# A change to a kernel

A Trainium2 kernel in Tile. Each change is traced through the code before it is run; then its result is given, and at the end why.

## The inputs

The reference program's inputs, by name, type and shape:

~~~text
L0_attn_x: float32 [4, 1024, 1024]
L0_attn_Wq: float32 [1024, 1024]
L0_attn_Wv: float32 [1024, 1024]
L0_attn_Wg: float32 [1024, 1024]
L0_attn_Wo: float32 [1024, 1024]
L0_attn_beta: float32 [16]
L0_attn_ln_g: float32 [1024]
L0_attn_ln_b: float32 [1024]
L0_ffn_router_w: float32 [64, 1024]
L0_ffn_w1: float32 [64, 384, 1024]
L0_ffn_v1: float32 [64, 384, 1024]
L0_ffn_w2: float32 [64, 384, 1024]
~~~

## The kernel

This version passes the check below.

~~~python
from contextlib import ExitStack
import concourse.bass as bass
import concourse.tile as tile
from concourse import mybir
from concourse._compat import with_exitstack
from concourse.masks import make_identity
F32 = mybir.dt.float32
I32 = mybir.dt.int32
AF = mybir.ActivationFunctionType
ALU = mybir.AluOpType
AX = mybir.AxisListType
PSUM = bass.MemoryType.PSUM
DRAM = bass.MemoryType.DRAM
P = 128
B, S, D = 4, 1024, 1024
NTOK = B * S
KD = D // P
KH = KD // 2
SH = S // 2
NM = SH // P
E, K, F, C = 64, 8, 384, 128
KF = F // P
ROW = D + E
NROW = NTOK + C
EPS = 1e-5
EXP_MIN = -87.3
TAKEN = -1.0e30
NSLOT = 7
BLOCKS = ((0, 0), (1, 0), (1, 1), (0, 1))
def left_sums(eng, t):
    eng.tensor_tensor(t[:, 4], t[:, 3], t[:, 2], ALU.add)
    eng.tensor_tensor(t[:, 5], t[:, 4], t[:, 0], ALU.subtract)
    eng.tensor_tensor(t[:, 3], t[:, 0], t[:, 3], ALU.subtract)
    eng.tensor_tensor(t[:, 6], t[:, 1], t[:, 5], ALU.subtract)
def right_sums(eng, blocks, new):
    t3 = blocks["T3"] = new("T3")
    eng.tensor_tensor(t3, blocks["B22"], blocks["B12"], ALU.subtract)
    t1 = blocks["T1"] = blocks.pop("B12")
    eng.tensor_tensor(t1, t1, blocks["B11"], ALU.subtract)
    t2 = blocks["T2"] = new("T2")
    eng.tensor_tensor(t2, blocks["B22"], t1, ALU.subtract)
    t4 = blocks["T4"] = new("T4")
    eng.tensor_tensor(t4, blocks["B21"], t2, ALU.subtract)
def product(nc, psum, pool, lhs, blocks, c11, c12, c22, name):
    def acc(ps, slot, right, start, stop):
        for k in range(KH):
            nc.tensor.matmul(
                ps,
                lhsT=lhs[:, slot, k, :],
                rhs=blocks[right][:, k, :],
                start=start and k == 0,
                stop=stop and k == KH - 1,
                skip_group_check=True,
            )
    def copied(ps, part):
        t = pool.tile([P, SH], F32, tag="sc", name=f"sc{part}_{name}")
        nc.scalar.copy(t, ps)
        return t
    a = psum.tile([P, SH], F32, tag="a", name=f"pa_{name}")
    acc(a, 0, "B11", True, True)
    s1 = copied(a, 1)
    b = psum.tile([P, SH], F32, tag="b", name=f"pb_{name}")
    acc(b, 1, "B21", True, True)
    nc.vector.tensor_tensor(c11, b, s1, ALU.add)
    c = psum.tile([P, SH], F32, tag="c", name=f"pc_{name}")
    acc(c, 4, "T1", True, True)
    s5 = copied(c, 5)
    acc(a, 5, "T2", False, True)
    s2 = copied(a, 2)
    acc(c, 6, "B22", False, True)
    nc.vector.tensor_tensor(c12, c, s2, ALU.add)
    acc(a, 3, "T3", False, True)
    nc.vector.tensor_tensor(c22, a, s5, ALU.add)
    acc(a, 2, "T4", False, True)
    return a
@with_exitstack
def kernel_body(
    ctx: ExitStack,
    tc: tile.TileContext,
    x: bass.AP,
    wq: bass.AP,
    wv: bass.AP,
    wg: bass.AP,
    wo: bass.AP,
    beta: bass.AP,
    ln_g: bass.AP,
    ln_b: bass.AP,
    router: bass.AP,
    w1: bass.AP,
    v1: bass.AP,
    w2: bass.AP,
    out: bass.AP,
):
    nc = tc.nc
    const = ctx.enter_context(tc.tile_pool(name="const", bufs=1))
    dram = ctx.enter_context(tc.tile_pool(name="dram", bufs=1, space=DRAM))
    rows = dram.tile([NROW, ROW], F32, name="rows")
    gated = dram.tile([B, NM, P, 4, KH, P], F32, name="gated")
    wsum = dram.tile([3, NM, P, NSLOT, KH, P], F32, name="wsum")
    ident = const.tile([P, P], F32, name="ident")
    make_identity(nc, ident)
    idx = const.tile([P, E], I32, name="idx")
    attn_and_routing(
        tc, const, ident, rows, gated, wsum, idx, x, (wv, wq, wg), beta, ln_g, ln_b, router, out
    )
    experts_and_output(tc, ident, rows, gated, idx, wo, w1, v1, w2, out)
@with_exitstack
def attn_and_routing(
    ctx, tc, const, ident, rows, gated, wsum, idx, x, wvqg, beta, ln_g, ln_b, router, out
):
    nc = tc.nc
    xpool = ctx.enter_context(tc.tile_pool(name="x", bufs=4))
    quarter = ctx.enter_context(tc.tile_pool(name="quarter", bufs=8))
    wpool = ctx.enter_context(tc.tile_pool(name="attn_w", bufs=2))
    one = ctx.enter_context(tc.tile_pool(name="one", bufs=1))
    line = ctx.enter_context(tc.tile_pool(name="line", bufs=5))
    scratch = ctx.enter_context(tc.tile_pool(name="scratch", bufs=4))
    small = ctx.enter_context(tc.tile_pool(name="small", bufs=2))
    ps_p = ctx.enter_context(tc.tile_pool(name="ps_p", bufs=2, space=PSUM))
    ps_t = ctx.enter_context(tc.tile_pool(name="ps_t", bufs=1, space=PSUM))
    ps_r = ctx.enter_context(tc.tile_pool(name="ps_r", bufs=1, space=PSUM))
    lam = one.tile([P, KD], F32, name="lam")
    nc.scalar.dma_start(out=lam, in_=beta)
    nc.scalar.activation(lam, lam, AF.Sigmoid)
    g_sb = one.tile([P, KD], F32, name="g_sb")
    nc.scalar.dma_start(out=g_sb, in_=ln_g)
    b_sb = one.tile([P, KD], F32, name="b_sb")
    nc.scalar.dma_start(out=b_sb, in_=ln_b)
    r_sb = one.tile([P, KD, E], F32, name="r_sb")
    nc.scalar.dma_start(out=r_sb, in_=router)
    eps = one.tile([P, 1], F32, name="eps")
    nc.gpsimd.memset(eps, EPS)
    mean_w = one.tile([P, P], F32, name="mean_w")
    nc.gpsimd.memset(mean_w, 1.0 / D)
    zero = line.tile([P, D], F32, tag="line", name="zero")
    nc.vector.memset(zero, 0.0)
    nc.gpsimd.dma_start(out=rows[NTOK:NROW, 0:D], in_=zero)
    nc.gpsimd.dma_start(out=rows[NTOK:NROW, D:ROW], in_=zero[:, 0:E])
    nc.gpsimd.dma_start(out=out[NTOK:NROW, :], in_=zero)
    key_i = line.tile([E, S], I32, tag="line", name="key_i")
    nc.gpsimd.iota(key_i, pattern=[[-B, S]], base=0, channel_multiplier=0)
    key0 = one.tile([E, S], F32, name="key0")
    nc.vector.tensor_copy(key0, key_i)
    best = one.tile([E, C], F32, name="best")
    nc.vector.memset(best, 0.0)
    quarters = {}
    sels = {}
    def prep(b, h):
        blocks = quarters.setdefault(b, {})
        xs = []
        mv = small.tile([P, NM, 2], F32, tag="mv", name=f"mv_{b}_{h}")
        for j in range(NM):
            t = xpool.tile([P, D], F32, tag="x", name=f"x_{b}_{h}_{j}")
            r0 = b * S + h * SH + j * P
            nc.sync.dma_start(out=t, in_=x[r0 : r0 + P, :])
            st = small.tile([P, 2, 6], F32, tag="st", name=f"st_{b}_{h}_{j}")
            for i in range(2):
                nc.vector.bn_stats(st[:, i, :], t[:, i * 512 : (i + 1) * 512])
            nc.vector.bn_aggr(mv[:, j, :], st)
            xs.append(t)
        rs = small.tile([P, NM], F32, tag="rs", name=f"rs_{b}_{h}")
        nc.scalar.activation(rs, mv[:, :, 1], AF.Sqrt, bias=eps)
        nc.vector.reciprocal(rs, rs)
        for i in range(2):
            blocks[f"B{i + 1}{h + 1}"] = quarter.tile(
                [P, KH, SH], F32, tag="quarter", name=f"xT_{b}_{h}_{i}"
            )
        for j, t in enumerate(xs):
            nc.vector.tensor_scalar(
                t, t, mv[:, j, 0:1], rs[:, j : j + 1], ALU.subtract, ALU.mult
            )
            r0 = b * S + h * SH + j * P
            nc.gpsimd.dma_start(out=rows[r0 : r0 + P, 0:D], in_=t)
            for i in range(2):
                pt = ps_t.tile([P, KH, P], F32, tag="t", name=f"pt_{b}_{h}_{j}_{i}")
                for k in range(KH):
                    c = i * KH + k
                    nc.tensor.transpose(pt[:, k, :], t[:, c * P : (c + 1) * P], ident)
                nc.scalar.copy(blocks[f"B{i + 1}{h + 1}"][:, :, j * P : (j + 1) * P], pt)
    def route(b, h):
        blocks = quarters[b]
        lg = ps_r.tile([P, NM, E], F32, tag="r", name=f"lg_{b}_{h}")
        for i in range(2):
            for j in range(NM):
                for k in range(KH):
                    nc.tensor.matmul(
                        lg[:, j, :],
                        lhsT=blocks[f"B{i + 1}{h + 1}"][:, k, j * P : (j + 1) * P],
                        rhs=r_sb[:, i * KH + k, :],
                        start=(i == 0 and j == 0 and k == 0),
                        stop=(i == 1 and j == NM - 1 and k == KH - 1),
                        skip_group_check=True,
                    )
        wide = [P, NM, E]
        mx = small.tile([P, NM], F32, tag="mx", name=f"mx_{b}_{h}")
        nc.vector.tensor_reduce(mx, lg, AX.X, ALU.max)
        sh = small.tile(wide, F32, tag="sh", name=f"sh_{b}_{h}")
        nc.vector.tensor_tensor(sh, lg, mx.unsqueeze(2).to_broadcast(wide), ALU.subtract)
        nc.vector.tensor_scalar(sh, sh, EXP_MIN, None, ALU.max)
        sel = small.tile(wide, F32, tag="sel", name=f"sel_{b}_{h}")
        for j in range(NM):
            top = small.tile([P, K], F32, tag="top", name=f"top_{b}_{h}_{j}")
            nc.vector.max(top, sh[:, j, :])
            nc.vector.match_replace(sel[:, j, :], top, sh[:, j, :], TAKEN)
        nc.vector.tensor_tensor(sel, sel, sh, ALU.is_lt)
        nc.scalar.activation(sh, sh, AF.Exp)
        nc.vector.tensor_tensor(sh, sh, sel, ALU.mult)
        sm = small.tile([P, NM], F32, tag="sm", name=f"sm_{b}_{h}")
        nc.vector.tensor_reduce(sm, sh, AX.X, ALU.add)
        nc.vector.reciprocal(sm, sm)
        nc.vector.tensor_tensor(sh, sh, sm.unsqueeze(2).to_broadcast(wide), ALU.mult)
        r0 = b * S + h * SH
        nc.gpsimd.dma_start(
            out=rows[r0 : r0 + SH, D:ROW].rearrange("(j p) e -> p j e", p=P), in_=sh
        )
        sels[b, h] = sel
    def take(b):
        cur = one.tile([E, C + S], F32, tag="cur", name=f"cur_{b}")
        for h in range(2):
            sT = ps_r.tile([E, SH], F32, tag="r", name=f"sT_{b}_{h}")
            for j in range(NM):
                nc.tensor.transpose(
                    sT[:, j * P : (j + 1) * P], sels[b, h][:, j, :], ident
                )
            cols = slice(h * SH, (h + 1) * SH)
            nc.vector.scalar_tensor_tensor(
                cur[:, C + h * SH : C + (h + 1) * SH],
                key0[:, cols],
                float(NTOK - b),
                sT,
                ALU.add,
                ALU.mult,
            )
        nc.vector.tensor_copy(cur[:, 0:C], best)
        for r in range(C // 8):
            eight = best[:, r * 8 : r * 8 + 8]
            nc.vector.max(eight, cur)
            if r < C // 8 - 1:
                nc.vector.match_replace(cur, eight, cur, 0.0)
    def sums(b):
        right_sums(
            nc.vector,
            quarters[b],
            lambda n: quarter.tile([P, KH, SH], F32, tag="quarter", name=f"x{n}_{b}"),
        )
    def load_block(to, w, i, c0, n):
        nc.sync.dma_start(
            out=to,
            in_=w[i * SH : (i + 1) * SH, c0 : c0 + n].rearrange("(k p) n -> p k n", p=P),
        )
    def weights(b, w, m):
        t = wpool.tile([P, NSLOT, KH, P], F32, tag="w", name=f"w_{b}_{w}_{m}")
        if b == 0:
            for slot, (i, o) in enumerate(BLOCKS):
                load_block(t[:, slot], wvqg[w], i, o * SH + m * P, P)
            left_sums(nc.gpsimd, t)
            nc.sync.dma_start(out=wsum[w, m], in_=t)
        else:
            nc.sync.dma_start(out=t, in_=wsum[w, m])
        return t
    H0, H1 = slice(0, SH), slice(SH, S)
    def states(b, m):
        lo = line.tile([P, S], F32, tag="line", name=f"lo_{b}_{m}")
        hi = line.tile([P, S], F32, tag="line", name=f"hi_{b}_{m}")
        c21 = product(
            nc, ps_p, scratch, weights(b, 0, m), quarters[b],
            lo[:, H0], lo[:, H1], hi[:, H1], f"v_{b}_{m}",
        )
        def scan(to, of, c, initial):
            decay = lam[:, c : c + 1].to_broadcast([P, to.shape[-1]])
            nc.vector.tensor_tensor_scan(to, decay, of, initial, ALU.mult, ALU.add)
        scan(lo, lo, m, 0.0)
        scan(hi[:, H0], c21, m + KH, 0.0)
        scan(hi[:, H1], hi[:, H1], m + KH, hi[:, SH - 1 : SH])
        return lo, hi
    for h in range(2):
        prep(0, h)
        route(0, h)
    sums(0)
    for b in range(B):
        nc.sync.dma_start(out=out[b * S : (b + 1) * S, :], in_=x[b * S : (b + 1) * S, :])
        y = one.tile([P, KD, S], F32, tag="y", name=f"y_{b}")
        shift = one.tile([P, S], F32, tag="shift", name=f"shift_{b}")
        sum1 = one.tile([P, S], F32, tag="sum1", name=f"sum1_{b}")
        sum2 = one.tile([P, S], F32, tag="sum2", name=f"sum2_{b}")
        def all_channels(t, h, name):
            ps = ps_r.tile([P, SH], F32, tag="r", name=name)
            nc.tensor.matmul(
                ps, lhsT=mean_w, rhs=t[:, h * SH : (h + 1) * SH], start=True, stop=True
            )
            return ps
        for m in range(NM):
            lo, hi = states(b, m)
            c21 = product(
                nc, ps_p, scratch, weights(b, 1, m), quarters[b],
                y[:, m, H0], y[:, m, H1], y[:, m + KH, H1], f"q_{b}_{m}",
            )
            nc.vector.tensor_tensor(y[:, m + KH, H0], c21, hi[:, H0], ALU.mult)
            nc.vector.tensor_tensor(y[:, m, :], y[:, m, :], lo, ALU.mult)
            nc.vector.tensor_tensor(y[:, m + KH, H1], y[:, m + KH, H1], hi[:, H1], ALU.mult)
            if m == 0:
                nc.gpsimd.tensor_tensor(sum1, y[:, 0, :], y[:, KH, :], ALU.add)
                for h, cols in enumerate((H0, H1)):
                    ps = all_channels(sum1, h, f"sh_{b}_{h}")
                    nc.scalar.activation(shift[:, cols], ps, AF.Copy, scale=float(NM))
            for i, c in enumerate((m, m + KH)):
                nc.vector.tensor_tensor(y[:, c, :], y[:, c, :], shift, ALU.subtract)
                sq = line.tile([P, S], F32, tag="line", name=f"sq_{b}_{c}")
                if m == 0 and i == 0:
                    nc.scalar.activation(sum2, y[:, c, :], AF.Square)
                    continue
                nc.scalar.activation(sq, y[:, c, :], AF.Square)
                nc.gpsimd.tensor_tensor(sum2, sum2, sq, ALU.add)
                nc.gpsimd.tensor_tensor(
                    sum1, y[:, 0, :] if m == 0 else sum1, y[:, c, :], ALU.add
                )
            if m == 0 and b + 1 < B:
                prep(b + 1, 0)
                route(b + 1, 0)
        mean = one.tile([P, S], F32, tag="shift", name=f"mean_{b}")
        rstd = one.tile([P, S], F32, tag="rstd", name=f"rstd_{b}")
        for h, cols in enumerate((H0, H1)):
            ps = all_channels(sum1, h, f"mean_{b}_{h}")
            nc.scalar.copy(mean[:, cols], ps)
        nc.scalar.activation(rstd, mean, AF.Square)
        for h, cols in enumerate((H0, H1)):
            ps = all_channels(sum2, h, f"var_{b}_{h}")
            nc.vector.tensor_tensor(rstd[:, cols], ps, rstd[:, cols], ALU.subtract)
        nc.scalar.activation(rstd, rstd, AF.Sqrt, bias=eps)
        nc.vector.reciprocal(rstd, rstd)
        for m in range(NM):
            if m == NM - 1 and b + 1 < B:
                prep(b + 1, 1)
                route(b + 1, 1)
                sums(b + 1)
            lo = line.tile([P, S], F32, tag="line", name=f"glo_{b}_{m}")
            hi = line.tile([P, S], F32, tag="line", name=f"ghi_{b}_{m}")
            c21 = product(
                nc, ps_p, scratch, weights(b, 2, m), quarters[b],
                lo[:, H0], lo[:, H1], hi[:, H1], f"g_{b}_{m}",
            )
            nc.scalar.activation(hi[:, H0], c21, AF.Silu)
            nc.scalar.activation(lo, lo, AF.Silu)
            nc.scalar.activation(hi[:, H1], hi[:, H1], AF.Silu)
            for i, (c, gate) in enumerate(((m, lo), (m + KH, hi))):
                yc = y[:, c, :]
                nc.vector.tensor_tensor(yc, yc, mean, ALU.subtract)
                nc.vector.scalar_tensor_tensor(
                    yc, yc, g_sb[:, c : c + 1], rstd, ALU.mult, ALU.mult
                )
                nc.vector.scalar_tensor_tensor(
                    yc, yc, b_sb[:, c : c + 1], gate, ALU.add, ALU.mult
                )
                for h in range(2):
                    slot = (0, 1)[i] if h == 0 else (3, 2)[i]
                    nc.gpsimd.dma_start(
                        out=gated[b, :, :, slot, m, :].rearrange("u p j -> p u j"),
                        in_=yc[:, h * SH : (h + 1) * SH].rearrange("p (u j) -> p u j", u=NM),
                    )
        take(b)
    kT = ps_r.tile([P, E], F32, tag="r", name="kT")
    nc.tensor.transpose(kT, best, ident[0:E, 0:E])
    spare_i = small.tile([P, 1], I32, tag="spare_i", name="spare_i")
    nc.gpsimd.iota(spare_i, pattern=[[0, 1]], base=NTOK - NTOK // B, channel_multiplier=1)
    spare = small.tile([P, 1], F32, tag="spare", name="spare")
    nc.vector.tensor_copy(spare, spare_i)
    t_i = small.tile([P, E], I32, tag="t_i", name="t_i")
    nc.vector.tensor_scalar(t_i, kT, -1.0, float(NTOK), ALU.mult, ALU.add)
    b_i = small.tile([P, E], I32, tag="b_i", name="b_i")
    nc.vector.tensor_scalar(b_i, t_i, B - 1, 10, ALU.bitwise_and, ALU.logical_shift_left)
    s_i = small.tile([P, E], I32, tag="s_i", name="s_i")
    nc.vector.tensor_scalar(s_i, t_i, 2, None, ALU.logical_shift_right)
    r_f = small.tile([P, E], F32, tag="r_f", name="r_f")
    nc.vector.tensor_tensor(r_f, b_i, s_i, ALU.add)
    empty = small.tile([P, E], F32, tag="empty", name="empty")
    nc.vector.tensor_scalar(empty, kT, 0.0, spare, ALU.is_equal, ALU.mult)
    nc.vector.tensor_tensor(idx, r_f, empty, ALU.add)
@with_exitstack
def experts_and_output(ctx, tc, ident, rows, gated, idx, wo, w1, v1, w2, out):
    nc = tc.nc
    wpool = ctx.enter_context(tc.tile_pool(name="exp_w", bufs=6))
    opool = ctx.enter_context(tc.tile_pool(name="out_w", bufs=1))
    ypool = ctx.enter_context(tc.tile_pool(name="gated", bufs=2))
    xpool = ctx.enter_context(tc.tile_pool(name="xg", bufs=2))
    work = ctx.enter_context(tc.tile_pool(name="work", bufs=2))
    scratch = ctx.enter_context(tc.tile_pool(name="o_scratch", bufs=4))
    ps_p = ctx.enter_context(tc.tile_pool(name="ps_o", bufs=1, space=PSUM))
    ps_t = ctx.enter_context(tc.tile_pool(name="ps_et", bufs=1, space=PSUM))
    ps_h = ctx.enter_context(tc.tile_pool(name="ps_eh", bufs=1, space=PSUM))
    ps_y = ctx.enter_context(tc.tile_pool(name="ps_ey", bufs=2, space=PSUM))
    def load(e):
        ts = []
        for n, w in (("w1", w1), ("v1", v1), ("w2", w2)):
            t = wpool.tile([P, KD * F], F32, tag="w", name=f"{n}_{e}")
            nc.sync.dma_start(out=t, in_=w[e])
            ts.append(t)
        return [
            t.rearrange("p (k f) -> p k f", k=k) for t, k in zip(ts, (KD, KD, KF))
        ]
    def gather(e):
        xg = xpool.tile([P, ROW], F32, tag="xg", name=f"xg_{e}")
        nc.gpsimd.indirect_dma_start(
            out=xg,
            out_offset=None,
            in_=rows,
            in_offset=bass.IndirectOffsetOnAxis(ap=idx[:, e : e + 1], axis=0),
        )
        wt = work.tile([P, 1], F32, tag="wt", name=f"wt_{e}")
        nc.gpsimd.tensor_copy(wt, xg[:, D + e : D + e + 1])
        return xg, wt
    def turned(e, xg):
        xT = work.tile([P, KD, P], F32, tag="xgT", name=f"xgT_{e}")
        for h in range(2):
            pt = ps_t.tile([P, 4, P], F32, tag="t", name=f"ept_{e}_{h}")
            for q in range(4):
                k = h * 4 + q
                nc.tensor.transpose(pt[:, q, :], xg[:, k * P : (k + 1) * P], ident)
            nc.scalar.copy(xT[:, h * 4 : h * 4 + 4, :], pt)
        return xT
    def hidden(e, xT, t1, tv):
        ph = []
        for n, w in enumerate((t1, tv)):
            ps = ps_h.tile([P, F], F32, tag=f"h{n}", name=f"h{n}_{e}")
            for k in range(KD):
                nc.tensor.matmul(
                    ps, lhsT=xT[:, k, :], rhs=w[:, k, :], start=(k == 0), stop=(k == KD - 1)
                )
            ph.append(ps)
        act = work.tile([P, F], F32, tag="act", name=f"act_{e}")
        nc.scalar.activation(act, ph[0], AF.Silu)
        nc.vector.tensor_tensor(act, act, ph[1], ALU.mult)
        return act
    def output(e, wt, act, t2):
        hT = work.tile([P, KF, P], F32, tag="hT", name=f"hT_{e}")
        pt = ps_t.tile([P, KF, P], F32, tag="t", name=f"hpt_{e}")
        for j in range(KF):
            nc.tensor.transpose(pt[:, j, :], act[:, j * P : (j + 1) * P], ident)
        nc.vector.tensor_copy(hT, pt)
        ys = xpool.tile([P, D], F32, tag="ys", name=f"ys_{e}")
        for h in range(2):
            cols = slice(h * 512, (h + 1) * 512)
            ps = ps_y.tile([P, 512], F32, tag="y", name=f"y_{e}_{h}")
            for j in range(KF):
                nc.tensor.matmul(
                    ps, lhsT=hT[:, j, :], rhs=t2[:, j, cols], start=(j == 0), stop=(j == KF - 1)
                )
            nc.vector.tensor_scalar(ys[:, cols], ps, wt, None, ALU.mult)
        nc.gpsimd.indirect_dma_start(
            out=out,
            out_offset=bass.IndirectOffsetOnAxis(ap=idx[:, e : e + 1], axis=0),
            in_=ys,
            in_offset=None,
            compute_op=ALU.add,
        )
    wo_b = {}
    def wo_block(name):
        return opool.tile([P, KH, SH], F32, tag=f"wo_{name}", name=f"wo_{name}")
    def load_block(to, w, i, c0, n):
        nc.sync.dma_start(
            out=to,
            in_=w[i * SH : (i + 1) * SH, c0 : c0 + n].rearrange("(k p) n -> p k n", p=P),
        )
    def load_wo():
        for name, (i, o) in zip(("B11", "B21", "B22", "B12"), BLOCKS):
            wo_b[name] = wo_block(name)
            load_block(wo_b[name], wo, i, o * SH, SH)
        right_sums(nc.vector, wo_b, wo_block)
    def load_gated(u):
        t = ypool.tile([P, NSLOT, KH, P], F32, tag="gated", name=f"gated_{u}")
        nc.sync.dma_start(out=t[:, 0:4], in_=gated[u // NM, u % NM])
        return t
    def project(u, t):
        b, m = u // NM, u % NM
        left_sums(nc.vector, t)
        lo = xpool.tile([P, D], F32, tag="o", name=f"olo_{u}")
        hi = xpool.tile([P, D], F32, tag="o", name=f"ohi_{u}")
        c21 = product(
            nc, ps_p, scratch, t, wo_b, lo[:, 0:SH], lo[:, SH:D], hi[:, SH:D], f"o_{u}"
        )
        nc.scalar.copy(hi[:, 0:SH], c21)
        for h, o in enumerate((lo, hi)):
            r0 = b * S + h * SH + m * P
            nc.gpsimd.dma_start(out=out[r0 : r0 + P, :], in_=o, accum_op=ALU.add)
    loaded, gathered = {}, {}
    def fetch(e):
        if e < E:
            loaded[e], gathered[e] = load(e), gather(e)
    units = B * NM
    per = E // units
    fetch(0)
    load_wo()
    y_next = load_gated(0)
    fetch(1)
    turn = turned(0, gathered[0][0])
    before = None
    for e in range(E):
        act = hidden(e, turn, loaded[e][0], loaded[e][1])
        fetch(e + 2)
        if e + 1 < E:
            turn = turned(e + 1, gathered[e + 1][0])
        if before is not None:
            output(*before)
        before = (e, gathered.pop(e)[1], act, loaded.pop(e)[2])
        if e % per == per - 1:
            u = e // per
            t, y_next = y_next, load_gated(u + 1) if u + 1 < units else None
            project(u, t)
    output(*before)
def kernel(**inputs):
    import numpy as np
    import concourse.bacc as bacc
    from concourse.bass_utils import run_bass_kernel_spmd
    a = {name: np.asarray(v) for name, v in inputs.items()}
    def channels(v):
        return v.reshape(KD, P).T
    def up(w):
        return w.reshape(E, F, KD, P).transpose(0, 3, 2, 1).reshape(E, P, KD * F)
    beta = a["L0_attn_beta"]
    given = {
        "x": a["L0_attn_x"].reshape(NTOK, D),
        "wq": a["L0_attn_Wq"],
        "wv": a["L0_attn_Wv"],
        "wg": a["L0_attn_Wg"],
        "wo": a["L0_attn_Wo"],
        "beta": channels(np.repeat(beta, D // beta.shape[0])),
        "ln_g": channels(a["L0_attn_ln_g"]),
        "ln_b": channels(a["L0_attn_ln_b"]),
        "router": a["L0_ffn_router_w"].reshape(E, KD, P).transpose(2, 1, 0),
        "w1": up(a["L0_ffn_w1"]),
        "v1": up(a["L0_ffn_v1"]),
        "w2": a["L0_ffn_w2"].reshape(E, KF, P, D).transpose(0, 2, 1, 3).reshape(E, P, KF * D),
    }
    nc = bacc.Bacc("TRN2", target_bir_lowering=False, num_devices=1)
    arrays, args = {}, []
    for name, v in given.items():
        v = np.ascontiguousarray(v)
        arrays[f"in_{name}_dram"] = v
        args.append(
            nc.dram_tensor(
                f"in_{name}_dram", v.shape, mybir.dt.from_np(v.dtype), kind="ExternalInput"
            ).ap()
        )
    args.append(nc.dram_tensor("out_0_dram", (NROW, D), F32, kind="ExternalOutput").ap())
    with tile.TileContext(nc) as tc:
        kernel_body(tc, *args)
    r = run_bass_kernel_spmd(nc, [arrays], core_ids=[0])
    return r.results[0]["out_0_dram"][0:NTOK].reshape(B, S, D)
~~~

## The check

Each version is built for the chip and then run in the instruction-level simulator with its race detector on. The run must end, and the outputs must be finite and agree with the reference within bounds. A version can fail by a data race, a semaphore race, a deadlock, NaN or inf, wrong values, a read of memory that it has not written, or a refusal by the build. The simulator fills memory that was never written with NaN and refuses most reads of bytes that still belong to an earlier tile. Tile gives a tile its slot at its first write; tiles of one tag take their slots in the order in which the code first writes them, while other ready work may be reordered; a deadlock over slots is found when the kernel is built.

## Change 1, to the kernel above

~~~diff
--- before.py
+++ after.py
@@ -41,7 +41,7 @@
     eng.tensor_tensor(t2, blocks["B22"], t1, ALU.subtract)
     t4 = blocks["T4"] = new("T4")
     eng.tensor_tensor(t4, blocks["B21"], t2, ALU.subtract)
-def product(nc, psum, pool, lhs, blocks, c11, c12, c22, name):
+def product(nc, psum, pool, lhs, blocks, c11, c12, c22, then, before, name):
     def acc(ps, slot, right, start, stop):
         for k in range(KH):
             nc.tensor.matmul(
@@ -61,6 +61,8 @@
     s1 = copied(a, 1)
     b = psum.tile([P, SH], F32, tag="b", name=f"pb_{name}")
     acc(b, 1, "B21", True, True)
+    if before is not None:
+        before()
     nc.vector.tensor_tensor(c11, b, s1, ALU.add)
     c = psum.tile([P, SH], F32, tag="c", name=f"pc_{name}")
     acc(c, 4, "T1", True, True)
@@ -71,8 +73,10 @@
     nc.vector.tensor_tensor(c12, c, s2, ALU.add)
     acc(a, 3, "T3", False, True)
     nc.vector.tensor_tensor(c22, a, s5, ALU.add)
-    acc(a, 2, "T4", False, True)
-    return a
+    def rest():
+        acc(a, 2, "T4", False, True)
+        then(a)
+    return rest
 @with_exitstack
 def kernel_body(
     ctx: ExitStack,
@@ -110,7 +114,7 @@
 ):
     nc = tc.nc
     xpool = ctx.enter_context(tc.tile_pool(name="x", bufs=4))
-    quarter = ctx.enter_context(tc.tile_pool(name="quarter", bufs=8))
+    quarter = ctx.enter_context(tc.tile_pool(name="quarter", bufs=9))
     wpool = ctx.enter_context(tc.tile_pool(name="attn_w", bufs=2))
     one = ctx.enter_context(tc.tile_pool(name="one", bufs=1))
     line = ctx.enter_context(tc.tile_pool(name="line", bufs=5))
@@ -194,7 +198,7 @@
         wide = [P, NM, E]
         mx = small.tile([P, NM], F32, tag="mx", name=f"mx_{b}_{h}")
         nc.vector.tensor_reduce(mx, lg, AX.X, ALU.max)
-        sh = small.tile(wide, F32, tag="sh", name=f"sh_{b}_{h}")
+        sh = one.tile(wide, F32, tag="sh", name=f"sh_{b}_{h}")
         nc.vector.tensor_tensor(sh, lg, mx.unsqueeze(2).to_broadcast(wide), ALU.subtract)
         nc.vector.tensor_scalar(sh, sh, EXP_MIN, None, ALU.max)
         sel = small.tile(wide, F32, tag="sel", name=f"sel_{b}_{h}")
@@ -237,6 +241,8 @@
             nc.vector.max(eight, cur)
             if r < C // 8 - 1:
                 nc.vector.match_replace(cur, eight, cur, 0.0)
+            if r % 2 == 1:
+                yield
     def sums(b):
         right_sums(
             nc.vector,
@@ -259,24 +265,14 @@
             nc.sync.dma_start(out=t, in_=wsum[w, m])
         return t
     H0, H1 = slice(0, SH), slice(SH, S)
-    def states(b, m):
-        lo = line.tile([P, S], F32, tag="line", name=f"lo_{b}_{m}")
-        hi = line.tile([P, S], F32, tag="line", name=f"hi_{b}_{m}")
-        c21 = product(
-            nc, ps_p, scratch, weights(b, 0, m), quarters[b],
-            lo[:, H0], lo[:, H1], hi[:, H1], f"v_{b}_{m}",
-        )
-        def scan(to, of, c, initial):
-            decay = lam[:, c : c + 1].to_broadcast([P, to.shape[-1]])
-            nc.vector.tensor_tensor_scan(to, decay, of, initial, ALU.mult, ALU.add)
-        scan(lo, lo, m, 0.0)
-        scan(hi[:, H0], c21, m + KH, 0.0)
-        scan(hi[:, H1], hi[:, H1], m + KH, hi[:, SH - 1 : SH])
-        return lo, hi
+    def scan(to, of, c, initial):
+        decay = lam[:, c : c + 1].to_broadcast([P, to.shape[-1]])
+        nc.vector.tensor_tensor_scan(to, decay, of, initial, ALU.mult, ALU.add)
     for h in range(2):
         prep(0, h)
         route(0, h)
     sums(0)
+    left = None
     for b in range(B):
         nc.sync.dma_start(out=out[b * S : (b + 1) * S, :], in_=x[b * S : (b + 1) * S, :])
         y = one.tile([P, KD, S], F32, tag="y", name=f"y_{b}")
@@ -289,34 +285,80 @@
                 ps, lhsT=mean_w, rhs=t[:, h * SH : (h + 1) * SH], start=True, stop=True
             )
             return ps
+        def states(m, left):
+            lo = line.tile([P, S], F32, tag="line", name=f"lo_{b}_{m}")
+            hi = line.tile([P, S], F32, tag="line", name=f"hi_{b}_{m}")
+            def then(c21):
+                scan(lo, lo, m, 0.0)
+                scan(hi[:, H0], c21, m + KH, 0.0)
+                scan(hi[:, H1], hi[:, H1], m + KH, hi[:, SH - 1 : SH])
+            left = product(
+                nc, ps_p, scratch, weights(b, 0, m), quarters[b],
+                lo[:, H0], lo[:, H1], hi[:, H1], then, left, f"v_{b}_{m}",
+            )
+            return lo, hi, left
+        def queries(m, lo, hi, left):
+            def then(c21):
+                nc.vector.tensor_tensor(y[:, m + KH, H0], c21, hi[:, H0], ALU.mult)
+                nc.vector.tensor_tensor(y[:, m, :], y[:, m, :], lo, ALU.mult)
+                nc.vector.tensor_tensor(y[:, m + KH, H1], y[:, m + KH, H1], hi[:, H1], ALU.mult)
+                if m == 0:
+                    nc.gpsimd.tensor_tensor(sum1, y[:, 0, :], y[:, KH, :], ALU.add)
+                    for h, cols in enumerate((H0, H1)):
+                        ps = all_channels(sum1, h, f"sh_{b}_{h}")
+                        nc.scalar.activation(shift[:, cols], ps, AF.Copy, scale=float(NM))
+                for i, c in enumerate((m, m + KH)):
+                    nc.vector.tensor_tensor(y[:, c, :], y[:, c, :], shift, ALU.subtract)
+                    if m == 0 and i == 0:
+                        nc.scalar.activation(sum2, y[:, c, :], AF.Square)
+                        continue
+                    sq = line.tile([P, S], F32, tag="line", name=f"sq_{b}_{c}")
+                    nc.scalar.activation(sq, y[:, c, :], AF.Square)
+                    nc.gpsimd.tensor_tensor(sum2, sum2, sq, ALU.add)
+                    nc.gpsimd.tensor_tensor(
+                        sum1, y[:, 0, :] if m == 0 else sum1, y[:, c, :], ALU.add
+                    )
+            return product(
+                nc, ps_p, scratch, weights(b, 1, m), quarters[b],
+                y[:, m, H0], y[:, m, H1], y[:, m + KH, H1], then, left, f"q_{b}_{m}",
+            )
+        def gates(m, left):
+            lo = line.tile([P, S], F32, tag="line", name=f"glo_{b}_{m}")
+            hi = line.tile([P, S], F32, tag="line", name=f"ghi_{b}_{m}")
+            def then(c21):
+                nc.scalar.activation(hi[:, H0], c21, AF.Silu)
+                nc.scalar.activation(lo, lo, AF.Silu)
+                nc.scalar.activation(hi[:, H1], hi[:, H1], AF.Silu)
+                for i, (c, gate) in enumerate(((m, lo), (m + KH, hi))):
+                    yc = y[:, c, :]
+                    nc.vector.tensor_tensor(yc, yc, mean, ALU.subtract)
+                    nc.vector.scalar_tensor_tensor(
+                        yc, yc, g_sb[:, c : c + 1], rstd, ALU.mult, ALU.mult
+                    )
+                    nc.vector.scalar_tensor_tensor(
+                        yc, yc, b_sb[:, c : c + 1], gate, ALU.add, ALU.mult
+                    )
+                    for h in range(2):
+                        slot = (0, 1)[i] if h == 0 else (3, 2)[i]
+                        nc.gpsimd.dma_start(
+                            out=gated[b, :, :, slot, m, :].rearrange("u p j -> p u j"),
+                            in_=yc[:, h * SH : (h + 1) * SH].rearrange("p (u j) -> p u j", u=NM),
+                        )
+            return product(
+                nc, ps_p, scratch, weights(b, 2, m), quarters[b],
+                lo[:, H0], lo[:, H1], hi[:, H1], then, left, f"g_{b}_{m}",
+            )
+        taking = take(b)
         for m in range(NM):
-            lo, hi = states(b, m)
-            c21 = product(
-                nc, ps_p, scratch, weights(b, 1, m), quarters[b],
-                y[:, m, H0], y[:, m, H1], y[:, m + KH, H1], f"q_{b}_{m}",
-            )
-            nc.vector.tensor_tensor(y[:, m + KH, H0], c21, hi[:, H0], ALU.mult)
-            nc.vector.tensor_tensor(y[:, m, :], y[:, m, :], lo, ALU.mult)
-            nc.vector.tensor_tensor(y[:, m + KH, H1], y[:, m + KH, H1], hi[:, H1], ALU.mult)
-            if m == 0:
-                nc.gpsimd.tensor_tensor(sum1, y[:, 0, :], y[:, KH, :], ALU.add)
-                for h, cols in enumerate((H0, H1)):
-                    ps = all_channels(sum1, h, f"sh_{b}_{h}")
-                    nc.scalar.activation(shift[:, cols], ps, AF.Copy, scale=float(NM))
-            for i, c in enumerate((m, m + KH)):
-                nc.vector.tensor_tensor(y[:, c, :], y[:, c, :], shift, ALU.subtract)
-                sq = line.tile([P, S], F32, tag="line", name=f"sq_{b}_{c}")
-                if m == 0 and i == 0:
-                    nc.scalar.activation(sum2, y[:, c, :], AF.Square)
-                    continue
-                nc.scalar.activation(sq, y[:, c, :], AF.Square)
-                nc.gpsimd.tensor_tensor(sum2, sum2, sq, ALU.add)
-                nc.gpsimd.tensor_tensor(
-                    sum1, y[:, 0, :] if m == 0 else sum1, y[:, c, :], ALU.add
-                )
-            if m == 0 and b + 1 < B:
+            lo, hi, left = states(m, left)
+            next(taking)
+            left = queries(m, lo, hi, left)
+            next(taking)
+            if m == 1 and b + 1 < B:
                 prep(b + 1, 0)
                 route(b + 1, 0)
+        left()
+        left = None
         mean = one.tile([P, S], F32, tag="shift", name=f"mean_{b}")
         rstd = one.tile([P, S], F32, tag="rstd", name=f"rstd_{b}")
         for h, cols in enumerate((H0, H1)):
@@ -333,46 +375,23 @@
                 prep(b + 1, 1)
                 route(b + 1, 1)
                 sums(b + 1)
-            lo = line.tile([P, S], F32, tag="line", name=f"glo_{b}_{m}")
-            hi = line.tile([P, S], F32, tag="line", name=f"ghi_{b}_{m}")
-            c21 = product(
-                nc, ps_p, scratch, weights(b, 2, m), quarters[b],
-                lo[:, H0], lo[:, H1], hi[:, H1], f"g_{b}_{m}",
-            )
-            nc.scalar.activation(hi[:, H0], c21, AF.Silu)
-            nc.scalar.activation(lo, lo, AF.Silu)
-            nc.scalar.activation(hi[:, H1], hi[:, H1], AF.Silu)
-            for i, (c, gate) in enumerate(((m, lo), (m + KH, hi))):
-                yc = y[:, c, :]
-                nc.vector.tensor_tensor(yc, yc, mean, ALU.subtract)
-                nc.vector.scalar_tensor_tensor(
-                    yc, yc, g_sb[:, c : c + 1], rstd, ALU.mult, ALU.mult
-                )
-                nc.vector.scalar_tensor_tensor(
-                    yc, yc, b_sb[:, c : c + 1], gate, ALU.add, ALU.mult
-                )
-                for h in range(2):
-                    slot = (0, 1)[i] if h == 0 else (3, 2)[i]
-                    nc.gpsimd.dma_start(
-                        out=gated[b, :, :, slot, m, :].rearrange("u p j -> p u j"),
-                        in_=yc[:, h * SH : (h + 1) * SH].rearrange("p (u j) -> p u j", u=NM),
-                    )
-        take(b)
+            left = gates(m, left)
+    left()
     kT = ps_r.tile([P, E], F32, tag="r", name="kT")
     nc.tensor.transpose(kT, best, ident[0:E, 0:E])
-    spare_i = small.tile([P, 1], I32, tag="spare_i", name="spare_i")
+    spare_i = small.tile([P, 1], I32, tag="rs", name="spare_i")
     nc.gpsimd.iota(spare_i, pattern=[[0, 1]], base=NTOK - NTOK // B, channel_multiplier=1)
-    spare = small.tile([P, 1], F32, tag="spare", name="spare")
+    spare = small.tile([P, 1], F32, tag="mx", name="spare")
     nc.vector.tensor_copy(spare, spare_i)
-    t_i = small.tile([P, E], I32, tag="t_i", name="t_i")
+    t_i = line.tile([P, E], I32, tag="line", name="t_i")
     nc.vector.tensor_scalar(t_i, kT, -1.0, float(NTOK), ALU.mult, ALU.add)
-    b_i = small.tile([P, E], I32, tag="b_i", name="b_i")
+    b_i = line.tile([P, E], I32, tag="line", name="b_i")
     nc.vector.tensor_scalar(b_i, t_i, B - 1, 10, ALU.bitwise_and, ALU.logical_shift_left)
-    s_i = small.tile([P, E], I32, tag="s_i", name="s_i")
+    s_i = line.tile([P, E], I32, tag="line", name="s_i")
     nc.vector.tensor_scalar(s_i, t_i, 2, None, ALU.logical_shift_right)
-    r_f = small.tile([P, E], F32, tag="r_f", name="r_f")
+    r_f = line.tile([P, E], F32, tag="line", name="r_f")
     nc.vector.tensor_tensor(r_f, b_i, s_i, ALU.add)
-    empty = small.tile([P, E], F32, tag="empty", name="empty")
+    empty = line.tile([P, E], F32, tag="line", name="empty")
     nc.vector.tensor_scalar(empty, kT, 0.0, spare, ALU.is_equal, ALU.mult)
     nc.vector.tensor_tensor(idx, r_f, empty, ALU.add)
 @with_exitstack
@@ -474,13 +493,14 @@
         left_sums(nc.vector, t)
         lo = xpool.tile([P, D], F32, tag="o", name=f"olo_{u}")
         hi = xpool.tile([P, D], F32, tag="o", name=f"ohi_{u}")
-        c21 = product(
-            nc, ps_p, scratch, t, wo_b, lo[:, 0:SH], lo[:, SH:D], hi[:, SH:D], f"o_{u}"
-        )
-        nc.scalar.copy(hi[:, 0:SH], c21)
-        for h, o in enumerate((lo, hi)):
-            r0 = b * S + h * SH + m * P
-            nc.gpsimd.dma_start(out=out[r0 : r0 + P, :], in_=o, accum_op=ALU.add)
+        def then(c21):
+            nc.scalar.copy(hi[:, 0:SH], c21)
+            for h, o in enumerate((lo, hi)):
+                r0 = b * S + h * SH + m * P
+                nc.gpsimd.dma_start(out=out[r0 : r0 + P, :], in_=o, accum_op=ALU.add)
+        return product(
+            nc, ps_p, scratch, t, wo_b, lo[:, 0:SH], lo[:, SH:D], hi[:, SH:D], then, None, f"o_{u}"
+        )
     loaded, gathered = {}, {}
     def fetch(e):
         if e < E:
@@ -492,7 +512,7 @@
     y_next = load_gated(0)
     fetch(1)
     turn = turned(0, gathered[0][0])
-    before = None
+    before = left = None
     for e in range(E):
         act = hidden(e, turn, loaded[e][0], loaded[e][1])
         fetch(e + 2)
@@ -504,7 +524,11 @@
         if e % per == per - 1:
             u = e // per
             t, y_next = y_next, load_gated(u + 1) if u + 1 < units else None
-            project(u, t)
+            left = project(u, t)
+        elif e % per == 0 and left is not None:
+            left()
+            left = None
+    left()
     output(*before)
 def kernel(**inputs):
     import numpy as np
~~~

### Trace

1. The hunks in order.
- `product`: new `then` and `before`; `before()` is called after the `b` matmuls. The T4 matmuls and the consumer move into the returned `rest`. Touches PSUM tags a, b, c.
- `quarter` goes from 8 to 9 buffers of 8 KiB.
- `sh` moves from `small` (2 buffers) to `one` (1 buffer).
- `take` becomes a generator that yields on odd `r`.
- `states`, `queries` and `gates` are closures defined inside `for b`, each with a local `then`.
- The first `m` loop advances `taking` twice per trip, `prep(b+1, 0)` moves to m == 1, and `left()` closes that loop.
- The gates loop ends with `left = gates(m, left)`; the only later `left()` follows the batch loop.
- Tail tiles move to tags rs, mx and line.
- `project` returns a deferred `rest`, called at `e % per == 0`.

2. Does SBUF still fit with `quarter` at 9?
- Bytes per partition, small tiles padded to 32: const 768; x 16384; quarter 73728; attn_w 2 × 14336 = 28672.
- `one`: lam, g_sb, b_sb and eps 128; r_sb 2048; mean_w 512; key0 4096; best 512; cur 4608; y 32768; shift, sum1, sum2 and rstd 16384; sh 1024. Together 62080.
- line 20480; scratch 8192; small 2 × (32+64+32+32+1024+32+32) = 2496.
- The sum is 212800. The Trainium skill's SBUF page gives about 208 KiB usable, 212992 bytes. It fits, with almost nothing to spare.

3. Does the generator finish every extraction? `C // 8` is 16, so yields follow r = 1, 3, ..., 15, eight in all. The loop makes 2 × 4 = 8 calls of `next`. The first covers both transposes and r = 0, 1; the eighth ends after r = 15. `sel_{b}_{h}` is read only in the first, before `route(b+1, 0)` at m == 1 writes a new `sel`. Complete.

4. PSUM slots under deferral. Tags a, b, c with two buffers are six banks; ps_t and ps_r add two, for eight. For products n and n+1: `pa_n` is open, `pa_{n+1}` takes the second slot, `pb_{n+1}` is written, then `before()` runs n's T4 matmuls and consumer. Product n+2 writes `a` only after that, so two slots suffice. Each group has its own bank, and `acc(a, 2, "T4", False, True)` starts nothing, so no bits of the other group are cleared. The ScalarE and VectorE reads between matmuls on one bank are ordered through the tile.

5. Weight slots. `weights(...)` for n+1 is evaluated before `product` runs, while n's tile still awaits `rest`: two tiles, two buffers. The n+2 load waits for n's `rest`, already called in n+1. Fine.

6. Quarter slots. A batch holds B11, B21, B22, T1 (in B12's tile), T2, T3, T4: seven. `prep(b+1, 0)` adds two: nine. B12 and B22 of b+1 take slots freed by gates(b, 3)'s earlier matmuls. At batch turn, seven of b+1 plus T4 of b are eight. The old count of 8 is one below seven plus two; the new count covers it, and the printed lines do not settle how the old version placed the ninth.

7. Line slots. In `queries(m)`, `before()` finishes the scans of lo and hi. Its own `then` runs in `states(m+1)`, after lo and hi of m+1 are requested and glimpsed by no write; the first write of the new lo, c11, follows `before()`. Two live tiles plus one `sq` stay below five.

8. What does a deferred `then` see when it is called? `product` receives `lhs` and `quarters[b]` as arguments, so `rest` keeps the right operands. `m`, `lo` and `hi` are locals of `gates`. But the body of `gates.then` also uses
`yc = y[:, c, :]`, `mean`, `rstd` and `out=gated[b, :, :, slot, m, :]`.
`y`, `mean`, `rstd` and `b` are variables of `attn_and_routing`, looked up at the call. Is any rebound between creation and call?

9. Trips by hand, b = 0. `states(0, None)` returns rest_v0; `queries(0)` calls it: y_0, b = 0. `queries(3)`'s rest is run by the explicit `left()` before `mean`: still y_0. `gates(0, left)` gets None; `gates(1)` runs gates 0's rest with y_0; `gates(3)` runs gates 2's. The rest of `gates(3)` stays in `left` and the batch loop turns.

10. Batch 1. The header sets b = 1, then `y = one.tile([P, KD, S], F32, tag="y", name=f"y_{b}")` rebinds `y` to y_1. At m = 0, `states(m, left)` passes the gates(0, 3) rest as `before`, and `product` calls it after the `b` matmuls. Inside, `mean` and `rstd` are still batch 0's, since they are reassigned only after the first loop. `y` is y_1 and `b` is 1.

11. The first Vector instruction on it is `nc.vector.tensor_tensor(yc, yc, mean, ALU.subtract)` with yc = y_1[:, 3, :]. Who writes y_1 before that? The only producers are `queries`'s c11, c12, c22 outputs and its `then`. `queries(0)` of batch 1 comes after `states(0)`, and channel 3 is written only at m = 3. So yc is read before any write to y_1. The same holds for channel 7.

12. Which bytes are those? Tag y has one buffer, so y_1 takes y_0's slot at this very instruction's write. Its input bytes hold y_0's old data, not data of y_1. The simulator refuses most reads of bytes still belonging to an earlier tile. Had the read been allowed, gated[0] chunks 3 and 7 would never be stored and gated[1] would receive garbage, but that shows later.

13. Could a slot deadlock come first? y_1 needs y_0 released; y_0's recorded accessors all complete without y_1. No cycle arises there.

14. Remaining places. In `project`, `then` uses b, m, lo, hi, all locals of that call: sound. `left` from e = 1 is called at e = 2, and the last, from e = 63, by the final `left()`. Tail tiles t_i, b_i, s_i, r_f and empty are five on tag line: enough. `sh` with one buffer only serialises routes.

15. Weighing. Space, PSUM, the generator and weights close. The late-bound `y` in `gates.then` at each batch turn is certain on every schedule, first at b = 1, m = 0: a read of y_1 before anything wrote it, in a slot carrying y_0's bytes. Wrong values from the missing gated[0] chunks rank after. The forecast is a refused read of unwritten or foreign tile data.

Verdict before the run: it reads memory that it has not written, or goes out of bounds (chance of passing: 3 in 100).

### Result

The version read memory that it had not written, or went out of bounds.

~~~text
RuntimeError: Attempt to read data for sbuf tensor y_1_1504 (id: 182) accessed memory that's potentially conflicting with
  - y_0_421 (line 278, id: 61)
~~~

## Trying a fix

Steps 8 to 12 found this fault. The message's y_1_1504 is the `y` of batch 1, read by the deferred rest of `gates(3)` from batch 0. y_0_421, said to be allocated at line 278, still owns those bytes in the single `y` buffer.

~~~diff
--- before.py
+++ after.py
@@ -326,5 +326,5 @@
             lo = line.tile([P, S], F32, tag="line", name=f"glo_{b}_{m}")
             hi = line.tile([P, S], F32, tag="line", name=f"ghi_{b}_{m}")
-            def then(c21):
+            def then(c21, b=b, y=y, mean=mean, rstd=rstd):
                 nc.scalar.activation(hi[:, H0], c21, AF.Silu)
                 nc.scalar.activation(lo, lo, AF.Silu)
~~~

The defaults are evaluated when `gates` runs, after `mean` and `rstd` are set, so the deferred consumer keeps its batch. In program order y_1's first write, c11 of `queries(0)`, and the next `shift` write follow that consumer, so single buffers suffice. `queries` is flushed before any rebinding. No space is added. What remains is a slot cycle through the new y_0 uses, or a fault in the experts phase that was hidden; neither shows in a recount. Chance of passing: 91 in 100.

The patched version passed the check.

The run confirms that binding `b`, `y`, `mean` and `rstd` as defaults cures the fault; no slot cycle or hidden experts fault appeared in it. Of the four, only `b` and `y` are rebound before the deferred call; by the code, `mean` and `rstd` still name batch 0's tiles there, so their defaults are a precaution. It does not show the patched version on a chip, where it was not run. Nothing of the change is given up. `queries.then` still looks up `y`, `b`, `shift`, `sum1` and `sum2` late, and finds its own batch's only while its last call comes before the batch turns, as at the `left()` before `mean`.

## Why change 1 failed

The deciding rule is Python's late binding of closure variables, visible in the code: a name of the enclosing function is looked up at the call, a default when the `def` runs. The refusal is the simulator's rule. In the passing kernel the gate code ran in the same trip as its product, so no name could change in between.

By the code a chip would be harmed (not run): the last gate step of batch 0 works on y_1 and stores into gated[1], so the m = 3 part of gated[0] is never written.

The trace in hindsight. The forecast was right, by the true cause. Step 8 asked which names `then` looks up late, and steps 10 to 12 followed them to the turn of the batch.

Step 14 is false in "`left` from e = 1 is called at e = 2": units = 4 × 4 = 16 and per = 64 // 16 = 4, so the first `project` comes at e = 3 and its `left()` at e = 4. The last, from e = 63, is right.

Step 2 recounts to 212800 bytes, just under the page's about 208 KiB. That the run reached the simulator settles space and slot deadlock for the failing version, and the patched version passed as well. The missing gated[0] part, ranked second in step 15, comes from the same rebinding; the patched version does not have it.

To carry over. When a change defers a closure past the end of a loop trip, list every outer name its body reads and check whether the loop rebinds that name before the call, above all at the turn of the outer loop.
